# Conditional weight splitting on the vector engine, later weight gating on the tensor engine, and thinner cross-batch waits in the post-LN attention and FFN kernel

A Trainium2 kernel in raw Bass, reviewed for correctness before it was run.

## The reference

~~~python
import numpy as np
import jax
import jax.numpy as jnp
def _softmax(x, axis=-1):
    return jax.nn.softmax(x, axis=axis)
def _gelu(x):
    return jax.nn.gelu(x, approximate=True)
def _silu(x):
    return jax.nn.silu(x)
def _sigmoid(x):
    return jax.nn.sigmoid(x)
def _layernorm(x, axis=-1, eps=1e-05):
    m = jnp.mean(x, axis=axis, keepdims=True)
    v = jnp.var(x, axis=axis, keepdims=True)
    return (x - m) / jnp.sqrt(v + eps)
def _scatter_add(tgt, idx, src, axis=0):
    return tgt.at[idx].add(src)
def _segment_sum(src, seg, n):
    return jax.ops.segment_sum(src, seg, n)
kernel_name = 'mk_seq_postln_d1_jaxref_r4_934021'
def setup_inputs(seed: int=0):
    np.random.seed(seed)
    _w = jnp.asarray
    def _L0_attn_setup():
        import jax, jax.numpy as jnp
        import numpy as np
        B, T, D_MODEL = (2, 256, 256)
        H, DEPTH = (8, 5)
        DH = D_MODEL // H
        key = jax.random.key(seed)
        k_x, k_wp, k_bp, k_wv, k_wo = jax.random.split(key, 5)
        x = jax.random.normal(k_x, (B, T, D_MODEL), dtype=jnp.float32)
        Wp = jax.random.normal(k_wp, (D_MODEL, H * DEPTH), dtype=jnp.float32) * 0.02
        bp = jnp.zeros((H * DEPTH,), dtype=jnp.float32)
        Wv = jax.random.normal(k_wv, (D_MODEL, D_MODEL), dtype=jnp.float32) * 0.02
        Wo = jax.random.normal(k_wo, (D_MODEL, D_MODEL), dtype=jnp.float32) * 0.02
        return {'x': x, 'Wp': Wp, 'bp': bp, 'Wv': Wv, 'Wo': Wo}
    _L0_attn_in = _L0_attn_setup()
    def _L0_ffn_setup():
        import jax, jax.numpy as jnp
        import numpy as np
        DIM = 256
        HIDDEN = 768
        SCALE = 1.0 / 127.0
        def _dequant(w_int, dtype):
            return w_int.astype(dtype) * jnp.asarray(SCALE, dtype)
        key = jax.random.key(seed)
        k_x, k_g, k_u, k_d = jax.random.split(key, 4)
        x = jax.random.normal(k_x, (4, 512, DIM), dtype=jnp.float32)
        w_gate = jax.random.randint(k_g, (HIDDEN, DIM), -127, 128, dtype=jnp.int32)
        w_up = jax.random.randint(k_u, (HIDDEN, DIM), -127, 128, dtype=jnp.int32)
        w_down = jax.random.randint(k_d, (DIM, HIDDEN), -127, 128, dtype=jnp.int32)
        return {'x': x, 'w_gate': w_gate, 'w_up': w_up, 'w_down': w_down}
    _L0_ffn_in = _L0_ffn_setup()
    _d = {'L0_attn_x': _L0_attn_in['x'], 'L0_attn_Wp': _L0_attn_in['Wp'], 'L0_attn_bp': _L0_attn_in['bp'], 'L0_attn_Wv': _L0_attn_in['Wv'], 'L0_attn_Wo': _L0_attn_in['Wo'], 'L0_ffn_w_gate': _L0_ffn_in['w_gate'], 'L0_ffn_w_up': _L0_ffn_in['w_up'], 'L0_ffn_w_down': _L0_ffn_in['w_down']}
    _x0 = _d['L0_attn_x']
    _d['L0_attn_x'] = jax.random.normal(jax.random.fold_in(jax.random.key(seed), 1), (8, 1024, 256), dtype=_x0.dtype)
    del _x0
    return _d
def reference(L0_attn_x, L0_attn_Wp, L0_attn_bp, L0_attn_Wv, L0_attn_Wo, L0_ffn_w_gate, L0_ffn_w_up, L0_ffn_w_down):
    def _L0_attn_ref(x, Wp, bp, Wv, Wo):
        import jax, jax.numpy as jnp
        import numpy as np
        B, T, D_MODEL = (2, 256, 256)
        H, DEPTH = (8, 5)
        DH = D_MODEL // H
        Bx, Tx, d = x.shape
        paths = jax.nn.sigmoid(x @ Wp + bp)
        paths = paths.reshape(Bx, Tx, H, DEPTH).transpose(0, 2, 1, 3)
        pq = paths[:, :, :, None, :]
        pk = paths[:, :, None, :, :]
        agree = pq * pk + (1.0 - pq) * (1.0 - pk)
        sim = jnp.cumprod(agree, axis=-1).sum(axis=-1) / DEPTH
        mask = jnp.triu(jnp.ones((Tx, Tx), dtype=bool), k=1)
        sim = jnp.where(mask[None, None], -jnp.inf, sim)
        attn = jax.nn.softmax(sim, axis=-1)
        V = (x @ Wv).reshape(Bx, Tx, H, DH).transpose(0, 2, 1, 3)
        ctx = jnp.einsum('bhqk,bhkd->bhqd', attn, V)
        ctx = ctx.transpose(0, 2, 1, 3).reshape(Bx, Tx, d)
        return ctx @ Wo
    def _L0_ffn_ref(x, w_gate, w_up, w_down):
        import jax, jax.numpy as jnp
        import numpy as np
        DIM = 256
        HIDDEN = 768
        SCALE = 1.0 / 127.0
        def _dequant(w_int, dtype):
            return w_int.astype(dtype) * jnp.asarray(SCALE, dtype)
        wg = _dequant(w_gate, x.dtype)
        wu = _dequant(w_up, x.dtype)
        wd = _dequant(w_down, x.dtype)
        gate = jnp.einsum('bsd,hd->bsh', x, wg)
        up = jnp.einsum('bsd,hd->bsh', x, wu)
        h = jax.nn.silu(gate) * up
        return jnp.einsum('bsh,dh->bsd', h, wd)
    x = L0_attn_x
    x = _layernorm(x + _L0_attn_ref(x, L0_attn_Wp, L0_attn_bp, L0_attn_Wv, L0_attn_Wo), axis=-1)
    x = _layernorm(x + _L0_ffn_ref(x, L0_ffn_w_gate, L0_ffn_w_up, L0_ffn_w_down), axis=-1)
    return x
_drawn_inputs = setup_inputs
def setup_inputs(seed=0):
    import zlib
    import numpy as np
    out = dict(_drawn_inputs(seed))
    spreads = {'L0_attn_bp': (0.0, 0.8)}
    factors = {'L0_attn_Wp': 8.0, 'L0_attn_Wv': 4.439, 'L0_attn_Wo': 4.431}
    for name, (base, spread) in spreads.items():
        noise = np.random.default_rng([zlib.crc32(name.encode()), seed]).standard_normal(out[name].shape)
        drawn = base * np.exp(spread * noise) if base else spread * noise
        out[name] = jnp.asarray(drawn.astype(out[name].dtype))
    for name, factor in factors.items():
        out[name] = (out[name] * factor).astype(out[name].dtype)
    return out
~~~

## The kernel before

This version passed the check below.

~~~python
from contextlib import ExitStack
import concourse.bass as bass
from concourse import mybir
P = 128
ALU = mybir.AluOpType
ACT = mybir.ActivationFunctionType
AX = mybir.AxisListType
F32 = mybir.dt.float32
F16 = mybir.dt.float16
BF16 = mybir.dt.bfloat16
I32 = mybir.dt.int32
RMAX = bass.bass_isa.ReduceOp.max
DEPTH = 5
NF = 2 ** DEPTH
QUANT = 1.0 / 127.0
EPS = 1e-5
CH = 512
P_SLOTS = 3
LAG = 2
def bank_plan(names):
    plan, seen = {}, [0, 0]
    for n, name in enumerate(names):
        plan[name] = (n % 2, seen[n % 2])
        seen[n % 2] += 1
    return plan, seen
def seq_postln_kernel(nc, x, xT, Wp, bp, Wv, Wo, wgT, wuT, wdT, out):
    B, T, D = x.shape
    H = Wp.shape[1] // DEPTH
    DH = D // H
    F = wgT.shape[1]
    NT = T // P
    KD = D // P
    NG = H // 4
    NC = T // CH
    TC = CH // P
    M1 = F // P
    HD = H * DEPTH
    assert DH == 32 and NF == 32 and KD == 2 and NG == 2 and NC == 2
    CHUNKS = [(c, g) for c in range(NC) for g in range(NG)]
    STEPS = [(q, c, g, j) for q, (c, g) in enumerate(CHUNKS) for j in range(TC * (c + 1))]
    NS = len(STEPS)
    DIAG = [i for i, (q, c, g, j) in enumerate(STEPS) if j >= TC * c]
    LAST = {q: max(i for i, s in enumerate(STEPS) if s[0] == q) for q in range(len(CHUNKS))}
    NQ = len(CHUNKS)
    PAIR_USES = NS + NC * M1 // 2
    PRE = ["z"] + [f"v{n}" for n in range(NT // 2)] + [f"f{g}{c}" for g in range(NG) for c in range(NC)]
    SETUP = ["scale"]
    FIRST = SETUP + PRE
    TAIL = [f"d{c}{n}" for c in range(NC) for n in range(TC // 2)]
    WITH_NEXT = (["z", "o00", "o01", "x00", "x01"] + [f"v{n}" for n in range(NT // 2)] + ["o10", "o11"]
                 + [f"f{g}{c}" for g in range(NG) for c in range(NC)] + ["x10", "x11"] + TAIL)
    WITHOUT = ["o00", "o01", "x00", "x01", "o10", "o11", "x10", "x11"] + TAIL
    plan_first, n_first = bank_plan(FIRST)
    plan_next, n_next = bank_plan(WITH_NEXT)
    plan_last, _ = bank_plan(WITHOUT)
    with ExitStack() as ctx:
        def sb(name, shape, dt):
            return ctx.enter_context(nc.sbuf_tensor(name, shape, dt))
        def sem(name):
            return ctx.enter_context(nc.semaphore(name))
        xT_sb = sb("xT_sb", [P, KD, T], F32)
        x_sb = sb("x_sb", [P, NT, D], F32)
        v_sb = sb("v_sb", [P, NT, D], F32)
        z_sb = sb("z_sb", [P, NT, HD], F32)
        u_sb = sb("u_sb", [P, NT * H, DEPTH], F32)
        feat = sb("feat", [P, NT * H, NF], F32)
        phi_hi = sb("phi_hi", [P, NG, T], F16)
        phi_lo = sb("phi_lo", [P, NG, T], F16)
        key_stack = sb("key_stack", [P, H, T], F16)
        query_stack = sb("query_stack", [P, H, T], F16)
        probs = sb("probs", [P, P_SLOTS, 4, CH], F32)
        ctxT = sb("ctxT", [P, NG, CH], F32)
        ctx_raw = sb("ctx_raw", [P, CH], F32)
        den_raw = sb("den_raw", [P, CH], F32)
        den_inv = sb("den_inv", [P, CH], F32)
        x1 = sb("x1", [P, NT, D], F32)
        x1T_hi = sb("x1T_hi", [P, KD, T], F16)
        x1T_lo = sb("x1T_lo", [P, KD, T], F16)
        tanh_g = sb("tanh_g", [P, 2, CH], F32)
        gated = sb("gated", [P, 2, CH], F32)
        hid = sb("hid", [P, 2, CH], F32)
        hbuf = sb("hbuf", [P, 2 * NC * M1 * CH // 2], F32)
        half = NC * M1 * CH // 2
        hid_hi = hbuf[:, 0:half].bitcast(F16).rearrange("p (c m n) -> p c m n", c=NC, m=M1)
        hid_lo = hbuf[:, half:2 * half].bitcast(F16).rearrange("p (c m n) -> p c m n", c=NC, m=M1)
        WN = KD * F
        w_int = [hbuf[:, n * WN:(n + 1) * WN].bitcast(I32) for n in range(3)]
        w_rest = hbuf[:, 3 * WN:4 * WN]
        wv_sb = sb("wv_sb", [P, KD, D], F32)
        wp_sb = sb("wp_sb", [P, KD, HD], F32)
        bp_sb = sb("bp_sb", [P, HD], F32)
        wo_sb = sb("wo_sb", [P, KD, D], F32)
        w_parts = sb("w_parts", [P, 3, 3, WN], BF16)
        ident = sb("ident", [P, P], F32)
        ones = sb("ones", [P, 32], F32)
        scale_row = sb("scale_row", [1, P], F32)
        feat_scale = sb("feat_scale", [P, 1], F32)
        neg_half = sb("neg_half", [P, TC], F32)
        bn = sb("bn", [P, TC, 6], F32)
        mv = sb("mv", [P, TC, 2], F32)
        var_eps = sb("var_eps", [P, TC], F32)
        rstd = sb("rstd", [P, TC], F32)
        w_max = sb("w_max", [P, 4], F32)
        w_gmax = sb("w_gmax", [P, 4], F32)
        w_one = sb("w_one", [P, 2], F32)
        w_prod = sb("w_prod", [P, 1], F32)
        w_inv = sb("w_inv", [P, 1], F32)
        hid_scale = sb("hid_scale", [P, 1], F32)
        out_scale = sb("out_scale", [P, 1], F32)
        wide = sb("wide", [1, 1], I32)
        pair = [ctx.enter_context(nc.psum_tensor(f"pair{n}", [P, 2, CH], F32)) for n in range(2)]
        ctx_ps = ctx.enter_context(nc.psum_tensor("ctx_ps", [P, CH], F32))
        den_ps = ctx.enter_context(nc.psum_tensor("den_ps", [P, CH], F32))
        misc = [ctx.enter_context(nc.psum_tensor(f"misc{n}", [P, CH], F32)) for n in range(2)]
        xT_in = sem("xT_in")
        x_in = sem("x_in")
        weights_in = sem("weights_in")
        ints_in = sem("ints_in")
        stacks_in = sem("stacks_in")
        out_stored = sem("out_stored")
        ident_ready = sem("ident_ready")
        consts_ready = sem("consts_ready")
        scale_ready = sem("scale_ready")
        misc_filled = [sem(f"misc{n}_filled") for n in range(2)]
        misc_drained = [sem(f"misc{n}_drained") for n in range(2)]
        pair_filled = [sem(f"pair{n}_filled") for n in range(2)]
        pair_drained = [sem(f"pair{n}_drained") for n in range(2)]
        u_ready = sem("u_ready")
        feat_ready = sem("feat_ready")
        v_ready = sem("v_ready")
        phi_hi_ready = sem("phi_hi_ready")
        masked = sem("masked")
        pv_done = sem("pv_done")
        ctx_out = sem("ctx_out")
        den_out = sem("den_out")
        den_inv_ready = sem("den_inv_ready")
        ctxT_ready = sem("ctxT_ready")
        bn_ready = sem("bn_ready")
        mv_ready = sem("mv_ready")
        var_ready = sem("var_ready")
        rstd_ready = sem("rstd_ready")
        ln_done = sem("ln_done")
        x1T_hi_ready = sem("x1T_hi_ready")
        tanh_ready = sem("tanh_ready")
        gated_ready = sem("gated_ready")
        hid_hi_ready = sem("hid_hi_ready")
        hid_lo_ready = sem("hid_lo_ready")
        split_step = sem("split_step")
        w_max_ready = sem("w_max_ready")
        w_gmax_ready = sem("w_gmax_ready")
        ffn_scale_step = sem("ffn_scale_step")
        weights_split = sem("weights_split")
        def use(name, b, last=False):
            if b is None:
                return plan_first[name]
            k, n = (plan_last if last else plan_next)[name]
            return k, n_first[k] + b * n_next[k] + n
        x_v = x.rearrange("b (t p) d -> b p t d", p=P)
        xT_v = xT.rearrange("b (k p) t -> b p k t", p=P)
        out_v = out.rearrange("b (t p) d -> b p t d", p=P)
        block = ctx.enter_context(nc.Block())
        @block.sync
        def _(sp):
            def load_xT(b):
                sp.wait_ge(v_ready, (NT // 2) * b) if b is not 0 else None
                sp.dma_start(xT_sb[:, :, :], xT_v[b, :, :, :]).then_inc(xT_in, 16)
            def load_x(b):
                sp.dma_start(x_sb[:, :, :], x_v[b, :, :, :]).then_inc(x_in, 16)
            def stacks(b, it):
                for g in range(NG):
                    k, n = use(f"f{g}{NC - 1}", it)
                    sp.wait_ge(misc_drained[k], n + 1)
                    for q, (kp, qp) in enumerate([(phi_hi, phi_hi), (phi_hi, phi_lo),
                                                  (phi_lo, phi_hi), (phi_lo, phi_lo)]):
                        for stack, part in ((key_stack, kp), (query_stack, qp)):
                            for h in range(4):
                                sp.dma_start(stack[32 * q:32 * q + 32, 4 * g + h, :],
                                             part[32 * h:32 * h + 32, g, :]).then_inc(stacks_in, 16)
            load_xT(0)
            sp.dma_start(wp_sb[:, :, :], Wp.rearrange("(k p) n -> p k n", p=P)).then_inc(weights_in, 16)
            sp.dma_start(bp_sb[:, :], bp.rearrange("(a n) -> a n", a=1).partition_broadcast(P)).then_inc(weights_in, 16)
            sp.dma_start(wv_sb[:, :, :], Wv.rearrange("(k p) n -> p k n", p=P)).then_inc(weights_in, 16)
            sp.dma_start(wo_sb[:, :, :], Wo.rearrange("(k p) n -> p k n", p=P)).then_inc(weights_in, 16)
            load_x(0)
            for n, w in enumerate((wgT, wuT)):
                sp.dma_start(w_int[n].rearrange("p (k n) -> p k n", k=KD),
                             w.rearrange("(k p) n -> p k n", p=P)).then_inc(ints_in, 16)
            sp.dma_start(w_int[2].rearrange("p (m n) -> p m n", m=M1),
                         wdT.rearrange("(m p) n -> p m n", p=P)).then_inc(ints_in, 16)
            stacks(0, None)
            def batch(b, last):
                if not last:
                    load_xT(b + 1)
                    k, n = use("o11", b, last)
                    sp.wait_ge(misc_drained[k], n + 1)
                    load_x(b + 1)
                    stacks(b + 1, b)
                for c in range(NC):
                    sp.wait_ge(ln_done, 4 * TC * b + 2 * TC + TC * (c + 1))
                    sp.dma_start(out_v[b, :, TC * c:TC * (c + 1), :],
                                 x1[:, TC * c:TC * (c + 1), :]).then_inc(out_stored, 16)
            with sp.Fori(0, B - 1) as b:
                batch(b, False)
            batch(B - 1, True)
            sp.wait_ge(out_stored, 16 * NC * B)
        @block.gpsimd
        def _(pool):
            pool.memset(ident[:, :], 0.0).then_inc(ident_ready, 1)
            pool.memset(neg_half[:, :], -0.5).then_inc(consts_ready, 1)
            pool.memset(ones[:, :], 1.0).then_inc(consts_ready, 1)
            pool.wait_ge(ident_ready, 1)
            pool.affine_select(out=ident[:, :], in_=ident[:, :], compare_op=ALU.not_equal, fill=1.0,
                               base=0, pattern=[[-1, P]], channel_multiplier=1).then_inc(ident_ready, 1)
            pool.wait_ge(w_max_ready, 4)
            pool.partition_all_reduce(w_gmax[:, :], w_max[:, :], P, RMAX).then_inc(w_gmax_ready, 1)
            def mask(i, b):
                q, c, g, j = STEPS[i]
                off = P * j - CH * c
                steps_done = pool.compute_val(PAIR_USES * b + i + 1)
                pool.wait_ge(ident_ready, 2)
                pool.wait_ge(pair_drained[0], steps_done)
                pool.wait_ge(pair_drained[1], steps_done)
                tile = probs[:, i % P_SLOTS, :, off:off + P]
                pool.affine_select(out=tile, in_=tile, compare_op=ALU.is_ge, fill=0.0, base=0,
                                   pattern=[[0, 4], [1, P]], channel_multiplier=-1).then_inc(masked, 1)
            def rsqrt(n, b):
                pool.wait_ge(var_ready, 4 * b + n + 1)
                pool.tensor_tensor(rstd[:, :], var_eps[:, :], neg_half[:, :], ALU.pow).then_inc(rstd_ready, 1)
            def hidden_lo(c, m, b):
                n = c * M1 + m
                pool.wait_ge(hid_hi_ready, NC * M1 * b + n + 1)
                pool.tensor_tensor(hid_lo[:, c, m, :], hid[:, n % 2, :], hid_hi[:, c, m, :],
                                   ALU.subtract).then_inc(hid_lo_ready, 1)
            def batch(b, last):
                for i in range(NS):
                    if i in DIAG:
                        mask(i, b)
                    if i == LN_A0:
                        rsqrt(0, b)
                rsqrt(1, b)
                for c in range(NC):
                    for m in range(M1):
                        hidden_lo(c, m, b)
                for c in range(NC):
                    rsqrt(2 + c, b)
            with pool.Fori(0, B - 1) as b:
                batch(b, False)
            batch(B - 1, True)
        @block.scalar
        def _(act):
            def squash(it, b):
                k, n = use("z", it)
                act.wait_ge(misc_drained[k], n + 1)
                act.activation(u_sb[:, :, :].rearrange("p a d -> p (a d)"),
                               z_sb[:, :, :].rearrange("p t n -> p (t n)"),
                               ACT.Tanh, scale=0.5).then_inc(u_ready, 1)
            def values(it, b):
                for s in range(NT // 2):
                    k, n = use(f"v{s}", it)
                    act.wait_ge(misc_filled[k], n + 1)
                    act.activation(v_sb[:, 2 * s:2 * s + 2, :].rearrange("p t n -> p (t n)"),
                                   misc[k][:, :], ACT.Copy).then_inc(misc_drained[k], 1)
                    act.wait_ge(misc_drained[k], n + 1)
                    act.sem_inc(v_ready, 1)
            def phi_high(it, b):
                for g in range(NG):
                    for c in range(NC):
                        k, n = use(f"f{g}{c}", it)
                        act.wait_ge(misc_filled[k], n + 1)
                        if g == 0 and c == 0:
                            act.wait_ge(scale_ready, 1)
                            if it is not None:
                                act.wait_ge(stacks_in, 16 * 64 * b)
                        act.activation(phi_hi[:, g, CH * c:CH * (c + 1)], misc[k][:, :], ACT.Copy,
                                       scale=feat_scale[:, 0:1]).then_inc(phi_hi_ready, 1)
            def exps(i, b):
                q, c, g, j = STEPS[i]
                off = max(P * j - CH * c, 0)
                if i >= P_SLOTS or b is not 0:
                    act.wait_ge(pv_done, NS * b + max(i - P_SLOTS + 1, 0))
                for p in range(2):
                    act.wait_ge(pair_filled[p], PAIR_USES * b + i + 1)
                    act.activation(probs[:, i % P_SLOTS, 2 * p:2 * p + 2, off:CH],
                                   pair[p][:, :, off:CH], ACT.Exp).then_inc(pair_drained[p], 1)
            def x1_high(c, b, last):
                for k2 in range(KD):
                    k, n = use(f"x{c}{k2}", b, last)
                    act.wait_ge(misc_filled[k], n + 1)
                    act.activation(x1T_hi[:, k2, CH * c:CH * (c + 1)], misc[k][:, :],
                                   ACT.Copy).then_inc(x1T_hi_ready, 1)
            def gate_tanh(c, m, b):
                n = c * M1 + m
                act.wait_ge(pair_filled[n % 2], PAIR_USES * b + NS + n // 2 + 1)
                act.activation(tanh_g[:, n % 2, :], pair[n % 2][:, 0, :], ACT.Tanh,
                               scale=0.5 * QUANT).then_inc(tanh_ready, 1)
            def hidden_hi(c, m, b):
                n = c * M1 + m
                act.wait_ge(pair_drained[n % 2], PAIR_USES * b + NS + n // 2 + 1)
                act.activation(hid_hi[:, c, m, :], hid[:, n % 2, :], ACT.Copy).then_inc(hid_hi_ready, 1)
            squash(None, 0)
            values(None, 0)
            phi_high(None, 0)
            def batch(b, last):
                for i in range(NS):
                    exps(i, b)
                    if i == Z_AT and not last:
                        squash(b, b + 1)
                    if i == XT0_AT:
                        x1_high(0, b, last)
                if not last:
                    values(b, b + 1)
                    phi_high(b, b + 1)
                for n in range(NC * M1 + 1):
                    if n < NC * M1:
                        gate_tanh(n // M1, n % M1, b)
                    if n >= 1:
                        hidden_hi((n - 1) // M1, (n - 1) % M1, b)
                    if n == M1 - 2:
                        x1_high(1, b, last)
            with act.Fori(0, B - 1) as b:
                batch(b, False)
            batch(B - 1, True)
        @block.vector
        def _(dve):
            def bias_add(it, b):
                k, n = use("z", it)
                dve.wait_ge(misc_filled[k], n + 1)
                dve.tensor_tensor(z_sb[:, :, :], misc[k][:, 0:NT * HD].rearrange("p (t n) -> p t n", t=NT),
                                  bp_sb[:, :].rearrange("p (a n) -> p a n", a=1).to_broadcast([P, NT, HD]),
                                  ALU.add).then_inc(misc_drained[k], 1)
            def features(b, levels):
                for m in levels:
                    w = 2 ** m
                    if m == 0:
                        dve.wait_ge(u_ready, b + 1)
                    dve.wait_ge(feat_ready, DEPTH * b + m)
                    dve.tensor_tensor(feat[:, :, w:2 * w], feat[:, :, 0:w],
                                      u_sb[:, :, m:m + 1].to_broadcast([P, NT * H, w]),
                                      ALU.mult).then_inc(feat_ready, 1)
            def phi_low(it, b):
                for s in range(NG * NC):
                    g, c = divmod(s, NC)
                    k, n = use(f"f{g}{c}", it)
                    cols = slice(CH * c, CH * (c + 1))
                    dve.wait_ge(phi_hi_ready, NG * NC * b + s + 1)
                    dve.scalar_tensor_tensor(out=phi_lo[:, g, cols], in0=misc[k][:, :],
                                             scalar=feat_scale[:, 0:1], in1=phi_hi[:, g, cols],
                                             op0=ALU.mult, op1=ALU.subtract).then_inc(misc_drained[k], 1)
            def normalise(q, b):
                c, g = CHUNKS[q]
                dve.wait_ge(pv_done, NS * b + LAST[q] + 1)
                if q >= 1 or b is not 0:
                    dve.wait_ge(ctxT_ready, NQ * b + q)
                dve.tensor_copy(ctx_raw[:, :], ctx_ps[:, :]).then_inc(ctx_out, 1)
                dve.tensor_copy(den_raw[:, :], den_ps[:, :]).then_inc(den_out, 1)
                dve.wait_ge(den_out, NQ * b + q + 1)
                dve.reciprocal(den_inv[:, :], den_raw[:, :]).then_inc(den_inv_ready, 1)
                dve.wait_ge(den_inv_ready, NQ * b + q + 1)
                dve.wait_ge(ctx_out, NQ * b + q + 1)
                dve.tensor_tensor(ctxT[:, g, :], ctx_raw[:, :], den_inv[:, :], ALU.mult)\
                    .then_inc(ctxT_ready, 1)
            def residual(c, b, last):
                for s in range(TC // 2):
                    k, n = use(f"o{c}{s}", b, last)
                    t = TC * c + 2 * s
                    dve.wait_ge(misc_filled[k], n + 1)
                    if s == 0 and c == 0:
                        dve.wait_ge(x_in, 16 * (b + 1))
                        if b is not 0:
                            dve.wait_ge(out_stored, 16 * NC * b)
                    dve.tensor_tensor(x1[:, t:t + 2, :], misc[k][:, :].rearrange("p (t n) -> p t n", t=2),
                                      x_sb[:, t:t + 2, :], ALU.add).then_inc(misc_drained[k], 1)
            def ffn_residual(c, b, last):
                for s in range(TC // 2):
                    k, n = use(f"d{c}{s}", b, last)
                    t = TC * c + 2 * s
                    dve.wait_ge(misc_filled[k], n + 1)
                    dve.scalar_tensor_tensor(out=x1[:, t:t + 2, :].rearrange("p t n -> p (t n)"),
                                             in0=misc[k][:, :], scalar=out_scale[:, 0:1],
                                             in1=x1[:, t:t + 2, :].rearrange("p t n -> p (t n)"),
                                             op0=ALU.mult, op1=ALU.add).then_inc(misc_drained[k], 1)
            def ln_stats(kind, c, b, last):
                ln = NC * kind + c
                if ln >= 1 or b is not 0:
                    dve.wait_ge(ln_done, 4 * TC * b + TC * ln)
                for s in range(TC // 2):
                    k, n = use(f"{'od'[kind]}{c}{s}", b, last)
                    dve.wait_ge(misc_drained[k], n + 1)
                    for t in (2 * s, 2 * s + 1):
                        dve.bn_stats(bn[:, t, :], x1[:, TC * c + t, :]).then_inc(bn_ready, 1)
                rows_done = dve.compute_val(4 * TC * b + TC * (ln + 1))
                dve.wait_ge(weights_in, 16 * 4)
                dve.wait_ge(bn_ready, rows_done)
                for t in range(TC):
                    dve.bn_aggr(mv[:, t, :], bn[:, t, :]).then_inc(mv_ready, 1)
                dve.wait_ge(mv_ready, 4 * TC * b + TC * ln + TC)
                dve.tensor_scalar(var_eps[:, :], mv[:, :, 1], EPS, None, ALU.add).then_inc(var_ready, 1)
            def ln_apply(kind, c, b):
                ln = NC * kind + c
                dve.wait_ge(rstd_ready, 4 * b + ln + 1)
                for t in range(TC):
                    row = x1[:, TC * c + t, :]
                    dve.tensor_scalar(row, row, mv[:, t, 0:1], rstd[:, t:t + 1],
                                      ALU.subtract, ALU.mult).then_inc(ln_done, 1)
            def x1_low(c, b, last):
                for k2 in range(KD):
                    k, n = use(f"x{c}{k2}", b, last)
                    cols = slice(CH * c, CH * (c + 1))
                    dve.wait_ge(x1T_hi_ready, NC * KD * b + KD * c + k2 + 1)
                    dve.tensor_tensor(x1T_lo[:, k2, cols], misc[k][:, :], x1T_hi[:, k2, cols],
                                      ALU.subtract).then_inc(misc_drained[k], 1)
            def hidden(c, m, b):
                n = c * M1 + m
                p, s = n % 2, n % 2
                dve.wait_ge(tanh_ready, NC * M1 * b + n + 1)
                dve.wait_ge(pair_drained[p], PAIR_USES * b + NS + n // 2)
                dve.scalar_tensor_tensor(out=gated[:, s, :], in0=tanh_g[:, s, :], scalar=1.0,
                                         in1=pair[p][:, 0, :], op0=ALU.add, op1=ALU.mult)\
                    .then_inc(gated_ready, 1)
                dve.wait_ge(gated_ready, NC * M1 * b + n + 1)
                if n >= 2 or b is not 0:
                    dve.wait_ge(hid_lo_ready, NC * M1 * b + max(n - 1, 0))
                dve.scalar_tensor_tensor(out=hid[:, s, :], in0=gated[:, s, :], scalar=hid_scale[:, 0:1],
                                         in1=pair[p][:, 1, :], op0=ALU.mult, op1=ALU.mult)\
                    .then_inc(pair_drained[p], 1)
            dve.memset(feat[:, :, 0:1], 1.0)
            row = scale_row[:, :].rearrange("a (h f) -> a h f", h=4)
            for m in range(DEPTH + 1):
                c_m = sum(2.0 ** -l for l in range(max(m, 1), DEPTH + 1)) / DEPTH
                lo, hi = (0, 1) if m == 0 else (2 ** (m - 1), 2 ** m)
                ins = dve.memset(row[:, :, lo:hi], c_m ** 0.5)
            ins.then_inc(consts_ready, 1)
            k, n = use("scale", None)
            dve.wait_ge(misc_filled[k], n + 1)
            dve.tensor_copy(feat_scale[:, :], misc[k][:, 0:1]).then_inc(misc_drained[k], 1)
            dve.wait_ge(misc_drained[k], n + 1)
            dve.sem_inc(scale_ready, 1)
            dve.wait_ge(weights_in, 16 * 4)
            bias_add(None, 0)
            features(0, range(DEPTH))
            phi_low(None, 0)
            dve.wait_ge(ints_in, 16 * 3)
            step = 0
            def then(ins):
                nonlocal step
                step += 1
                ins.then_inc(split_step, 1)
                dve.wait_ge(split_step, step)
            for n in range(3):
                part = [w_parts[:, n, k, :] for k in range(3)]
                then(dve.tensor_copy(w_rest[:, :], w_int[n]))
                dve.tensor_reduce(w_max[:, n:n + 1], w_rest[:, :], AX.X, ALU.max,
                                  apply_absolute_value=True).then_inc(w_max_ready, 1)
                then(dve.tensor_copy(part[0], w_rest[:, :]))
                then(dve.tensor_tensor(w_rest[:, :], w_rest[:, :], part[0], ALU.subtract))
                then(dve.tensor_reduce(w_one[:, 0:1] if n == 0 else w_one[:, 1:2], w_rest[:, :], AX.X,
                                       ALU.max, apply_absolute_value=True))
                if n >= 1:
                    then(dve.tensor_tensor(w_one[:, 0:1], w_one[:, 0:1], w_one[:, 1:2], ALU.max))
                then(dve.tensor_copy(part[1], w_rest[:, :]))
                then(dve.tensor_tensor(w_rest[:, :], w_rest[:, :], part[1], ALU.subtract))
                then(dve.tensor_copy(part[2], w_rest[:, :]))
            dve.tensor_copy(w_max[:, 3:4], w_one[:, 0:1]).then_inc(w_max_ready, 1)
            dve.wait_ge(w_gmax_ready, 1)
            chain = 0
            def scaled(ins):
                nonlocal chain
                chain += 1
                ins.then_inc(ffn_scale_step, 1)
                dve.wait_ge(ffn_scale_step, chain)
            scaled(dve.tensor_scalar(w_one[:, :], w_gmax[:, 0:2], 1.0, None, ALU.max))
            scaled(dve.tensor_tensor(w_prod[:, :], w_one[:, 0:1], w_one[:, 1:2], ALU.mult))
            scaled(dve.reciprocal(w_inv[:, :], w_prod[:, :]))
            scaled(dve.tensor_scalar(hid_scale[:, :], w_inv[:, :], 0.25, None, ALU.mult))
            scaled(dve.tensor_scalar(out_scale[:, :], w_prod[:, :], 2.0 * QUANT ** 3, None, ALU.mult))
            dve.tensor_scalar(wide[:, :], w_gmax[0:1, 3:4], 0.0, None, ALU.is_gt).then_inc(weights_split, 1)
            def batch(b, last):
                for i in range(NS + LAG):
                    if i == Z_AT and not last:
                        bias_add(b, b + 1)
                    if not last and Z_AT < i <= Z_AT + DEPTH:
                        features(b + 1, [i - Z_AT - 1])
                    for q in range(NQ):
                        if i == LAST[q] + LAG:
                            normalise(q, b)
                    if i == LN_A0:
                        residual(0, b, last)
                        ln_stats(0, 0, b, last)
                    if i == LN_A0 + 1:
                        ln_apply(0, 0, b)
                    if i == XT0_AT:
                        x1_low(0, b, last)
                residual(1, b, last)
                ln_stats(0, 1, b, last)
                if not last:
                    phi_low(b, b + 1)
                ln_apply(0, 1, b)
                for n in range(NC * M1):
                    if n == M1 - 1:
                        x1_low(1, b, last)
                    hidden(n // M1, n % M1, b)
                for c in range(NC):
                    ffn_residual(c, b, last)
                    ln_stats(1, c, b, last)
                    ln_apply(1, c, b)
            with dve.Fori(0, B - 1) as b:
                batch(b, False)
            batch(B - 1, True)
        @block.tensor
        def _(pe):
            def claim(name, it, last=False):
                k, n = use(name, it, last)
                if n is not 0:
                    pe.wait_ge(misc_drained[k], n)
                return k
            def paths(it, b):
                k = claim("z", it)
                pe.wait_ge(xT_in, 16 * (b + 1))
                for t in range(NT):
                    for d in range(KD):
                        mm = pe.matmul(misc[k][:, t * HD:(t + 1) * HD], xT_sb[:, d, t * P:(t + 1) * P],
                                       wp_sb[:, d, :], start=(d == 0), stop=(d == KD - 1))
                mm.then_inc(misc_filled[k], 1)
            def values(it, b):
                for s in range(NT // 2):
                    k = claim(f"v{s}", it)
                    for t in (2 * s, 2 * s + 1):
                        for d in range(KD):
                            mm = pe.matmul(misc[k][:, (t % 2) * D:(t % 2 + 1) * D],
                                           xT_sb[:, d, t * P:(t + 1) * P], wv_sb[:, d, :],
                                           start=(d == 0), stop=(d == KD - 1))
                    mm.then_inc(misc_filled[k], 1)
            def turn_features(it, b):
                pe.wait_ge(feat_ready, DEPTH * (b + 1))
                tiles = feat[:, :, :].rearrange("p (t h) f -> p t (h f)", h=H)
                for g in range(NG):
                    for c in range(NC):
                        k = claim(f"f{g}{c}", it)
                        for t in range(TC):
                            mm = pe.transpose(misc[k][:, t * P:(t + 1) * P],
                                              tiles[:, TC * c + t, g * P:(g + 1) * P], ident[:, :])
                        mm.then_inc(misc_filled[k], 1)
            def scores(i, b):
                q, c, g, j = STEPS[i]
                off = max(P * j - CH * c, 0)
                if i == 0:
                    pe.wait_ge(stacks_in, 16 * 64 * (b + 1))
                for p in range(2):
                    if i >= 1 or b is not 0:
                        pe.wait_ge(pair_drained[p], PAIR_USES * b + i)
                    for s in range(2):
                        h = 4 * g + 2 * p + s
                        mm = pe.matmul(pair[p][:, s, off:CH], key_stack[:, h, P * j:P * (j + 1)],
                                       query_stack[:, h, CH * c + off:CH * (c + 1)], start=True, stop=True)
                    mm.then_inc(pair_filled[p], 1)
            def weigh(i, b):
                q, c, g, j = STEPS[i]
                off = max(P * j - CH * c, 0)
                first, final = j == 0, j == TC * (c + 1) - 1
                if i == 0:
                    pe.wait_ge(v_ready, (NT // 2) * (b + 1))
                for p in range(2):
                    pe.wait_ge(pair_drained[p], PAIR_USES * b + i + 1)
                if i in DIAG:
                    pe.wait_ge(masked, len(DIAG) * b + DIAG.index(i) + 1)
                for bank, taken in ((ctx_ps, ctx_out), (den_ps, den_out)):
                    if first and (q >= 1 or b is not 0):
                        pe.wait_ge(taken, NQ * b + q)
                    for s in range(4):
                        h = 4 * g + s
                        w = v_sb[:, j, 32 * h:32 * h + 32] if bank is ctx_ps else ones[:, :]
                        mm = pe.matmul(bank[32 * s:32 * s + 32, off:CH], w,
                                       probs[:, i % P_SLOTS, s, off:CH], start=first, stop=final)
                mm.then_inc(pv_done, 1)
            def project(c, b, last):
                pe.wait_ge(ctxT_ready, NQ * b + NG * (c + 1))
                for s in range(TC // 2):
                    k = claim(f"o{c}{s}", b, last)
                    for t in (2 * s, 2 * s + 1):
                        for g in range(NG):
                            mm = pe.matmul(misc[k][:, (t % 2) * D:(t % 2 + 1) * D],
                                           ctxT[:, g, t * P:(t + 1) * P], wo_sb[:, g, :],
                                           start=(g == 0), stop=(g == NG - 1))
                    mm.then_inc(misc_filled[k], 1)
            def turn_x1(c, b, last):
                pe.wait_ge(ln_done, 4 * TC * b + TC * (c + 1))
                for k2 in range(KD):
                    k = claim(f"x{c}{k2}", b, last)
                    for t in range(TC):
                        mm = pe.transpose(misc[k][:, t * P:(t + 1) * P],
                                          x1[:, TC * c + t, k2 * P:(k2 + 1) * P], ident[:, :])
                    mm.then_inc(misc_filled[k], 1)
            def gate_up(c, m, b, parts):
                n = c * M1 + m
                p = n % 2
                pe.wait_ge(pair_drained[p], PAIR_USES * b + NS + n // 2)
                for w in range(2):
                    terms = [(a, k, d) for k in range(parts) for d in range(KD) for a in (x1T_hi, x1T_lo)]
                    for s, (a, k, d) in enumerate(terms):
                        mm = pe.matmul(pair[p][:, w, :], w_parts[:, w, k, d * F + m * P:d * F + (m + 1) * P],
                                       a[:, d, CH * c:CH * (c + 1)], start=(s == 0), stop=(s == len(terms) - 1))
                mm.then_inc(pair_filled[p], 1)
            def down(c, b, last, parts):
                pe.wait_ge(hid_lo_ready, NC * M1 * b + M1 * (c + 1))
                for s in range(TC // 2):
                    k = claim(f"d{c}{s}", b, last)
                    for t in (2 * s, 2 * s + 1):
                        terms = [(a, w, m) for w in range(parts) for m in range(M1) for a in (hid_hi, hid_lo)]
                        for e, (a, w, m) in enumerate(terms):
                            mm = pe.matmul(misc[k][:, (t % 2) * D:(t % 2 + 1) * D],
                                           a[:, c, m, t * P:(t + 1) * P],
                                           w_parts[:, 2, w, m * D:(m + 1) * D],
                                           start=(e == 0), stop=(e == len(terms) - 1))
                    mm.then_inc(misc_filled[k], 1)
            def feed_forward(b, last, parts):
                for c in range(NC):
                    k, n = use(f"x{c}{KD - 1}", b, last)
                    if c == 1:
                        turn_x1(1, b, last)
                    pe.wait_ge(misc_drained[k], n + 1)
                    for m in range(M1):
                        gate_up(c, m, b, parts)
                for c in range(NC):
                    down(c, b, last, parts)
            pe.wait_ge(consts_ready, 3)
            pe.wait_ge(ident_ready, 2)
            k, n = use("scale", None)
            pe.matmul(misc[k][:, 0:1], scale_row[:, :], ones[0:1, 0:1], start=True, stop=True)\
                .then_inc(misc_filled[k], 1)
            pe.wait_ge(weights_in, 16 * 4)
            paths(None, 0)
            values(None, 0)
            turn_features(None, 0)
            pe.wait_ge(weights_split, 1)
            rest_left = pe.value_load(wide[0:1, 0:1], min_val=0, max_val=1)
            def batch(b, last):
                for i in range(NS + LAG):
                    if i < NS:
                        scores(i, b)
                    if i >= LAG:
                        weigh(i - LAG, b)
                    if i == Z_AT and not last:
                        paths(b, b + 1)
                    if i == LN_A0 - 1:
                        project(0, b, last)
                    if i == XT0_AT:
                        turn_x1(0, b, last)
                if not last:
                    values(b, b + 1)
                project(1, b, last)
                if not last:
                    turn_features(b, b + 1)
                with pe.If(rest_left == 0):
                    feed_forward(b, last, 1)
                with pe.Else():
                    feed_forward(b, last, 3)
            with pe.Fori(0, B - 1) as b:
                batch(b, False)
            batch(B - 1, True)
Z_AT = 5
LN_A0 = 13
XT0_AT = 18
_OUTS = [((8, 1024, 256), 'float32')]
def kernel(L0_attn_x, L0_attn_Wp, L0_attn_bp, L0_attn_Wv, L0_attn_Wo, L0_ffn_w_gate, L0_ffn_w_up, L0_ffn_w_down):
    import numpy as _np
    import concourse.bacc as _bacc
    from concourse import mybir as _mybir
    from concourse.bass_utils import run_bass_kernel_spmd as _run
    lay = {
        "x": L0_attn_x,
        "xT": _np.asarray(L0_attn_x).transpose(0, 2, 1),
        "Wp": L0_attn_Wp, "bp": L0_attn_bp, "Wv": L0_attn_Wv, "Wo": L0_attn_Wo,
        "wgT": _np.asarray(L0_ffn_w_gate).T, "wuT": _np.asarray(L0_ffn_w_up).T,
        "wdT": _np.asarray(L0_ffn_w_down).T,
    }
    nc = _bacc.Bacc("TRN2", target_bir_lowering=False, num_devices=1)
    arrays, args = {}, []
    for name, a in lay.items():
        a = _np.ascontiguousarray(a)
        arrays[f"in_{name}_dram"] = a
        args.append(nc.dram_tensor(f"in_{name}_dram", a.shape, _mybir.dt.from_np(a.dtype), kind="ExternalInput").ap())
    for i, (shape, dtype) in enumerate(_OUTS):
        dt = _mybir.dt.from_np(_np.dtype(dtype))
        args.append(nc.dram_tensor(f"out_{i}_dram", shape, dt, kind="ExternalOutput").ap())
    seq_postln_kernel(nc, *args)
    r = _run(nc, [arrays], core_ids=[0])
    return r.results[0]["out_0_dram"]
~~~

## The change

The change shortens the start of the kernel. The vector engine now always makes only the first bf16 part of each integer weight, and makes the second and third parts only if a remainder exists. The tensor engine begins attention for batch 0 without waiting for the weight split, and waits for it just before the feed-forward. Waits at the start of each later batch that other semaphore chains already imply are removed, and the load of `x` moves behind the output stores so that `x_in` also covers reuse of `x1`.

~~~diff
--- before.py
+++ after.py
@@ -101,8 +101,9 @@
         var_eps = sb("var_eps", [P, TC], F32)
         rstd = sb("rstd", [P, TC], F32)
         w_max = sb("w_max", [P, 4], F32)
         w_gmax = sb("w_gmax", [P, 4], F32)
+        rest_max = sb("rest_max", [P, 3], F32)
         w_one = sb("w_one", [P, 2], F32)
         w_prod = sb("w_prod", [P, 1], F32)
         w_inv = sb("w_inv", [P, 1], F32)
         hid_scale = sb("hid_scale", [P, 1], F32)
@@ -161,9 +162,8 @@
         block = ctx.enter_context(nc.Block())
         @block.sync
         def _(sp):
             def load_xT(b):
-                sp.wait_ge(v_ready, (NT // 2) * b) if b is not 0 else None
                 sp.dma_start(xT_sb[:, :, :], xT_v[b, :, :, :]).then_inc(xT_in, 16)
             def load_x(b):
                 sp.dma_start(x_sb[:, :, :], x_v[b, :, :, :]).then_inc(x_in, 16)
             def stacks(b, it):
@@ -189,17 +189,18 @@
                          wdT.rearrange("(m p) n -> p m n", p=P)).then_inc(ints_in, 16)
             stacks(0, None)
             def batch(b, last):
                 if not last:
+                    sp.wait_ge(v_ready, (NT // 2) * (b + 1))
                     load_xT(b + 1)
-                    k, n = use("o11", b, last)
-                    sp.wait_ge(misc_drained[k], n + 1)
-                    load_x(b + 1)
                     stacks(b + 1, b)
                 for c in range(NC):
                     sp.wait_ge(ln_done, 4 * TC * b + 2 * TC + TC * (c + 1))
                     sp.dma_start(out_v[b, :, TC * c:TC * (c + 1), :],
                                  x1[:, TC * c:TC * (c + 1), :]).then_inc(out_stored, 16)
+                if not last:
+                    sp.wait_ge(out_stored, 16 * NC * (b + 1))
+                    load_x(b + 1)
             with sp.Fori(0, B - 1) as b:
                 batch(b, False)
             batch(B - 1, True)
             sp.wait_ge(out_stored, 16 * NC * B)
@@ -275,10 +276,10 @@
                                        scale=feat_scale[:, 0:1]).then_inc(phi_hi_ready, 1)
             def exps(i, b):
                 q, c, g, j = STEPS[i]
                 off = max(P * j - CH * c, 0)
-                if i >= P_SLOTS or b is not 0:
-                    act.wait_ge(pv_done, NS * b + max(i - P_SLOTS + 1, 0))
+                if i >= P_SLOTS:
+                    act.wait_ge(pv_done, NS * b + i - P_SLOTS + 1)
                 for p in range(2):
                     act.wait_ge(pair_filled[p], PAIR_USES * b + i + 1)
                     act.activation(probs[:, i % P_SLOTS, 2 * p:2 * p + 2, off:CH],
                                    pair[p][:, :, off:CH], ACT.Exp).then_inc(pair_drained[p], 1)
@@ -348,9 +349,9 @@
                                              op0=ALU.mult, op1=ALU.subtract).then_inc(misc_drained[k], 1)
             def normalise(q, b):
                 c, g = CHUNKS[q]
                 dve.wait_ge(pv_done, NS * b + LAST[q] + 1)
-                if q >= 1 or b is not 0:
+                if q >= 1:
                     dve.wait_ge(ctxT_ready, NQ * b + q)
                 dve.tensor_copy(ctx_raw[:, :], ctx_ps[:, :]).then_inc(ctx_out, 1)
                 dve.tensor_copy(den_raw[:, :], den_ps[:, :]).then_inc(den_out, 1)
                 dve.wait_ge(den_out, NQ * b + q + 1)
@@ -365,10 +366,8 @@
                     t = TC * c + 2 * s
                     dve.wait_ge(misc_filled[k], n + 1)
                     if s == 0 and c == 0:
                         dve.wait_ge(x_in, 16 * (b + 1))
-                        if b is not 0:
-                            dve.wait_ge(out_stored, 16 * NC * b)
                     dve.tensor_tensor(x1[:, t:t + 2, :], misc[k][:, :].rearrange("p (t n) -> p t n", t=2),
                                       x_sb[:, t:t + 2, :], ALU.add).then_inc(misc_drained[k], 1)
             def ffn_residual(c, b, last):
                 for s in range(TC // 2):
@@ -380,9 +379,9 @@
                                              in1=x1[:, t:t + 2, :].rearrange("p t n -> p (t n)"),
                                              op0=ALU.mult, op1=ALU.add).then_inc(misc_drained[k], 1)
             def ln_stats(kind, c, b, last):
                 ln = NC * kind + c
-                if ln >= 1 or b is not 0:
+                if ln >= 1:
                     dve.wait_ge(ln_done, 4 * TC * b + TC * ln)
                 for s in range(TC // 2):
                     k, n = use(f"{'od'[kind]}{c}{s}", b, last)
                     dve.wait_ge(misc_drained[k], n + 1)
@@ -417,10 +416,10 @@
                 dve.scalar_tensor_tensor(out=gated[:, s, :], in0=tanh_g[:, s, :], scalar=1.0,
                                          in1=pair[p][:, 0, :], op0=ALU.add, op1=ALU.mult)\
                     .then_inc(gated_ready, 1)
                 dve.wait_ge(gated_ready, NC * M1 * b + n + 1)
-                if n >= 2 or b is not 0:
-                    dve.wait_ge(hid_lo_ready, NC * M1 * b + max(n - 1, 0))
+                if n >= 2:
+                    dve.wait_ge(hid_lo_ready, NC * M1 * b + n - 1)
                 dve.scalar_tensor_tensor(out=hid[:, s, :], in0=gated[:, s, :], scalar=hid_scale[:, 0:1],
                                          in1=pair[p][:, 1, :], op0=ALU.mult, op1=ALU.mult)\
                     .then_inc(pair_drained[p], 1)
             dve.memset(feat[:, :, 0:1], 1.0)
@@ -439,29 +438,20 @@
             bias_add(None, 0)
             features(0, range(DEPTH))
             phi_low(None, 0)
             dve.wait_ge(ints_in, 16 * 3)
-            step = 0
-            def then(ins):
-                nonlocal step
-                step += 1
-                ins.then_inc(split_step, 1)
-                dve.wait_ge(split_step, step)
             for n in range(3):
-                part = [w_parts[:, n, k, :] for k in range(3)]
-                then(dve.tensor_copy(w_rest[:, :], w_int[n]))
-                dve.tensor_reduce(w_max[:, n:n + 1], w_rest[:, :], AX.X, ALU.max,
+                dve.tensor_copy(w_parts[:, n, 0, :], w_int[n]).then_inc(split_step, 1)
+                dve.tensor_reduce(w_max[:, n:n + 1], w_int[n], AX.X, ALU.max,
                                   apply_absolute_value=True).then_inc(w_max_ready, 1)
-                then(dve.tensor_copy(part[0], w_rest[:, :]))
-                then(dve.tensor_tensor(w_rest[:, :], w_rest[:, :], part[0], ALU.subtract))
-                then(dve.tensor_reduce(w_one[:, 0:1] if n == 0 else w_one[:, 1:2], w_rest[:, :], AX.X,
-                                       ALU.max, apply_absolute_value=True))
-                if n >= 1:
-                    then(dve.tensor_tensor(w_one[:, 0:1], w_one[:, 0:1], w_one[:, 1:2], ALU.max))
-                then(dve.tensor_copy(part[1], w_rest[:, :]))
-                then(dve.tensor_tensor(w_rest[:, :], w_rest[:, :], part[1], ALU.subtract))
-                then(dve.tensor_copy(part[2], w_rest[:, :]))
-            dve.tensor_copy(w_max[:, 3:4], w_one[:, 0:1]).then_inc(w_max_ready, 1)
+                dve.wait_ge(split_step, 3 * n + 1)
+                dve.tensor_tensor(w_rest[:, :], w_int[n], w_parts[:, n, 0, :], ALU.subtract)\
+                    .then_inc(split_step, 1)
+                dve.wait_ge(split_step, 3 * n + 2)
+                dve.tensor_reduce(rest_max[:, n:n + 1], w_rest[:, :], AX.X, ALU.max,
+                                  apply_absolute_value=True).then_inc(split_step, 1)
+                dve.wait_ge(split_step, 3 * n + 3)
+            dve.tensor_reduce(w_max[:, 3:4], rest_max[:, :], AX.X, ALU.max).then_inc(w_max_ready, 1)
             dve.wait_ge(w_gmax_ready, 1)
             chain = 0
             def scaled(ins):
                 nonlocal chain
@@ -472,9 +462,25 @@
             scaled(dve.tensor_tensor(w_prod[:, :], w_one[:, 0:1], w_one[:, 1:2], ALU.mult))
             scaled(dve.reciprocal(w_inv[:, :], w_prod[:, :]))
             scaled(dve.tensor_scalar(hid_scale[:, :], w_inv[:, :], 0.25, None, ALU.mult))
             scaled(dve.tensor_scalar(out_scale[:, :], w_prod[:, :], 2.0 * QUANT ** 3, None, ALU.mult))
-            dve.tensor_scalar(wide[:, :], w_gmax[0:1, 3:4], 0.0, None, ALU.is_gt).then_inc(weights_split, 1)
+            scaled(dve.tensor_scalar(wide[:, :], w_gmax[0:1, 3:4], 0.0, None, ALU.is_gt))
+            rest_left = dve.value_load(wide[0:1, 0:1], min_val=0, max_val=1)
+            with dve.If(rest_left == 1):
+                steps = 9
+                for n in range(3):
+                    dve.tensor_tensor(w_rest[:, :], w_int[n], w_parts[:, n, 0, :], ALU.subtract)\
+                        .then_inc(split_step, 1)
+                    dve.wait_ge(split_step, steps + 4 * n + 1)
+                    dve.tensor_copy(w_parts[:, n, 1, :], w_rest[:, :]).then_inc(split_step, 1)
+                    dve.wait_ge(split_step, steps + 4 * n + 2)
+                    dve.tensor_tensor(w_rest[:, :], w_rest[:, :], w_parts[:, n, 1, :], ALU.subtract)\
+                        .then_inc(split_step, 1)
+                    dve.wait_ge(split_step, steps + 4 * n + 3)
+                    dve.tensor_copy(w_parts[:, n, 2, :], w_rest[:, :]).then_inc(split_step, 1)
+                    dve.wait_ge(split_step, steps + 4 * n + 4)
+            dve.end_ifs()
+            dve.tensor_copy(w_one[:, :], w_gmax[:, 0:2]).then_inc(weights_split, 1)
             def batch(b, last):
                 for i in range(NS + LAG):
                     if i == Z_AT and not last:
                         bias_add(b, b + 1)
@@ -509,9 +515,9 @@
         @block.tensor
         def _(pe):
             def claim(name, it, last=False):
                 k, n = use(name, it, last)
-                if n is not 0:
+                if it is not None or n > 0:
                     pe.wait_ge(misc_drained[k], n)
                 return k
             def paths(it, b):
                 k = claim("z", it)
@@ -545,9 +551,9 @@
                 off = max(P * j - CH * c, 0)
                 if i == 0:
                     pe.wait_ge(stacks_in, 16 * 64 * (b + 1))
                 for p in range(2):
-                    if i >= 1 or b is not 0:
+                    if i >= 1:
                         pe.wait_ge(pair_drained[p], PAIR_USES * b + i)
                     for s in range(2):
                         h = 4 * g + 2 * p + s
                         mm = pe.matmul(pair[p][:, s, off:CH], key_stack[:, h, P * j:P * (j + 1)],
@@ -563,9 +569,9 @@
                     pe.wait_ge(pair_drained[p], PAIR_USES * b + i + 1)
                 if i in DIAG:
                     pe.wait_ge(masked, len(DIAG) * b + DIAG.index(i) + 1)
                 for bank, taken in ((ctx_ps, ctx_out), (den_ps, den_out)):
-                    if first and (q >= 1 or b is not 0):
+                    if first and q >= 1:
                         pe.wait_ge(taken, NQ * b + q)
                     for s in range(4):
                         h = 4 * g + s
                         w = v_sb[:, j, 32 * h:32 * h + 32] if bank is ctx_ps else ones[:, :]
@@ -630,10 +636,8 @@
             pe.wait_ge(weights_in, 16 * 4)
             paths(None, 0)
             values(None, 0)
             turn_features(None, 0)
-            pe.wait_ge(weights_split, 1)
-            rest_left = pe.value_load(wide[0:1, 0:1], min_val=0, max_val=1)
             def batch(b, last):
                 for i in range(NS + LAG):
                     if i < NS:
                         scores(i, b)
@@ -649,8 +653,10 @@
                     values(b, b + 1)
                 project(1, b, last)
                 if not last:
                     turn_features(b, b + 1)
+                pe.wait_ge(weights_split, 1)
+                rest_left = pe.value_load(wide[0:1, 0:1], min_val=0, max_val=1)
                 with pe.If(rest_left == 0):
                     feed_forward(b, last, 1)
                 with pe.Else():
                     feed_forward(b, last, 3)
~~~

## The check

The check is the build for the chip, then a run in the instruction-level simulator with its race detector on. The run must end, and the outputs must be finite and agree with the reference within bounds. The ways it can end:

A. it passes
B. a data race: two accesses to the same memory (SBUF, PSUM or DRAM) that nothing orders, a PSUM bank conflict among them
C. a semaphore race: a wait that different increments can meet, or an increment or clear that is not ordered with a wait and can change what the wait sees
D. deadlock or hang: instructions wait on each other for ever, whether the build finds the cycle, the simulator stops, or the run times out
E. NaN or inf turns up in an output or on the way
F. wrong values: finite, but they differ from the reference by more than the check allows
G. a read of memory that was never written or still holds another tile's data, or an access out of bounds
H. the build refuses the kernel: no space, an operand or instruction that the hardware rules do not allow, or a check of the builder such as low-precision accumulation
I. the chip stops the program with an error

## The review, before the run

**Removed cross-batch waits (most risk).** Each one needs a replacement chain from batch b to b+1.

- `probs`, `exps` with i < 3: the last `pv_done` (24 per batch) feeds `normalise(3)`, then `ctxT_ready`, then `project(1)`. PE then fills the pairs, which ACT awaits in `gate_tanh` before the next `exps(0)`. Pool's masks reach PE through `masked`. Safe.
- `pair`, `scores(0)`: `hidden_hi` waits for `pair_drained`, `hidden_lo` waits for `hid_hi_ready`, and `down` for c=1 waits for `hid_lo_ready` at 12(b+1). PE has therefore seen every pair reader, and DVE's increments precede ACT's next ones. Safe.
- `ctx_ps`/`den_ps`, `weigh` with q=0: DVE waits for `ctx_out` and `den_out` before it raises `ctxT_ready`, and `project(1)` waits for 4(b+1). Safe.
- `ctx_raw`, `normalise(0)`: the same chain returns to DVE through `misc_filled` in `residual(1)`. Safe.
- `hid`, n = 0 and 1: `down` follows all 12 `hid_lo` operations, and DVE waits for `d10` and `d11`. Safe.
- `bn`/`mv`/`rstd`, ln=0: SP waits for `ln_done` at 16(b+1), stores, waits for `out_stored`, and loads x. DVE waits for `x_in` in `residual(0)` before `ln_stats`. Pool's next `rstd` write follows through `var_ready`. Safe.

**`x1` and `x_sb` reuse.** `sp.wait_ge(out_stored, 16 * NC * (b + 1))` precedes `load_x(b + 1)`. That is 32 per trip from two stores of 16, with both needed. `residual(0, b+1)` waits for `x_in` at 16(b+2), so its write of `x1` follows both stores. The old reads of `x_sb` precede `ln_done`, because `ln_stats` waits for `misc_drained`. No cycle: the stores of batch b need nothing from batch b+1's x.

**`stacks` without the `o11` wait.** It still waits for f01 and f11 to drain. Those transposes follow every score matmul of the batch on PE, so `key_stack` and `query_stack` are free. `phi_high` still waits for 1024(b+1) on `stacks_in`.

**`xT_sb`.** The wait moved from inside `load_xT` to its caller with the same value, 4(b+1).

**Weight split.** `split_step` rises by three per weight, and the waits are 3n+1, 3n+2 and 3n+3, ending at 9. `w_rest` is rewritten only after its reduce is awaited. `w_max_ready` receives 3+1 increments and Pool waits for 4. `wide` is ordered before DVE's own load by `scaled`, and before PE's by `weights_split`. The conditional branch would count from 9 in steps of four, up to 21.

The inputs are integers in ±127, exact in bf16, so the remainder is 0. The branch is skipped and `parts` is 1. Parts 1 and 2 of `w_parts` are never written, and never read.

**`hbuf` aliasing.** 4·1536 = 6144 words fits exactly. ACT first overwrites `w_int` after `pair_drained` from `hidden`, which DVE issues after the split. The `w_max` reduces also complete before `w_gmax_ready`.

**Early PE start.** In batch 0, PE waits separately for stacks, v, masks and misc drains, so it did not need the old `weights_split` edge. `feed_forward` still follows that wait. DVE's split needs only the integer loads and Pool's reduce, which precedes Pool's masks, so there is no circular wait.

**dtypes and space.** Int32 now goes straight into `tensor_reduce` with absolute value, and into a `tensor_tensor` with a bf16 second input. The Trainium skill's page "VectorE: DVE Perf Modes" says integer operands are converted to fp32 and are exact below 2^24. All outputs are fp32 or bf16, and the values match the previous version's. SBUF use is about 194 KiB per partition against roughly 208 usable; `rest_max` adds 12 bytes.

**Least trusted place.** `with dve.If(rest_left == 1)` without an Else, closed by `dve.end_ifs()`. No other line uses that call. The int32 absolute reduce, and subtracting an integer from a loop expression in `NS * b + i - P_SLOTS + 1`, are also new to the builder. A failure would most likely be a build refusal. Nothing in the code shows any of these to be illegal.

Chances: A 77%, B 5%, C 3%, D 3%, E 1%, F 2%, G 1%, H 7%, I 1%.

Forecast: A.

## The result

The version passed the check.

## Which parts matter

Each of these was run through the same check:

- the change without its part at lines 193 to 280 (from `load_xT(b + 1)`) of the kernel before: failed with a data race ("RaceCondition: Single-core race (core 0) / WRITE(x1) without proper synchronization with prior op READ(x1) that updates out_stored to 208, but this WRITE only waited on out_stored >= 192. The prior op is SDMA packets on HWDGE queue of SP (qSPDynamicHW) engines 0,1,2,3,4,5,6,7,8,9,10,11,12,13,14,15 (#547 on engine 0). / Prior Instruction I-224 :  SP DMACopy out=[dt.float32@out_0_dram_set:R[SP_tmp_222][[256, 128], [32768, 4], [1, 256]], R64[SP_bcreg1_lo:SP_bcreg1_hi]] in=[dt.float32@x1_set:[[2048, 128], [256, 4], [1, 256]], R64[SP_bcreg1_lo:SP_bcreg1_hi]] ")
- the change without its part at lines 421 to 463 (from `if n >= 2 or b is not 0:`) of the kernel before: passed the check
- the change without its part at lines 476 to 549 (from `dve.tensor_scalar(wide[:, :], w_gmax[0:1, 3:4], 0.0, None, ALU.is_gt).`) of the kernel before: passed the check

## Why

**`x1` between batches.** The old kernel made the vector engine wait for the stores itself, with `dve.wait_ge(out_stored, 16 * NC * b)`. The new one deletes that line and moves the order into the sync engine: after a batch's two stores it runs `sp.wait_ge(out_stored, 16 * NC * (b + 1))`, and only then `load_x(b + 1)`. `residual(0, ...)` waits for `dve.wait_ge(x_in, 16 * (b + 1))` before it writes `x1`. So a batch's first write of `x1` follows both stores of the batch before. NC is 2, so each trip adds 32, and the wait asks for all of it.

A run decides this place. With the part at lines 193 to 280 left out, the load goes back to the middle of the batch while the vector engine's own wait stays deleted. The detector then reports a write of `x1` against a store that "updates out_stored to 208, but this WRITE only waited on out_stored >= 192". Twelve stores make 192, so 208 is the thirteenth store, the first of batch 6. In that variant the load for batch 7 is queued after those twelve stores and before the thirteenth. This fits the 192, though the message does not say where that number came from. The same part also holds the v_ready wait placed before `load_xT(b + 1)`, the removal of the `o11` wait, and the edit of `exps`. The run does not test those separately.

**The other thinner waits.** Most of the `b is not 0` conditions guarded the first steps of a later batch. Longer chains replace them. For `pair`, `down` waits for `hid_lo_ready` at 12(b+1), which follows `hid_hi_ready`, which follows `pair_drained`. For `ctx_ps` and `den_ps`, `project(1, ...)` waits for `ctxT_ready` at 4(b+1), and the vector engine raises that only after waiting for `ctx_out` and `den_out`. For `hid`, the vector engine waits for `d10` and `d11`, and `down` fills those after all twelve `hidden_lo` results. The whole version passed with the race detector on. Two runs put some of these waits back (`hid` in one, `pair` in `scores` in the other) and also passed, so restoring them changed no outcome; that the check does not need them is shown by the whole version passing without them. A chain that does not cover the last access leaves the buffer unordered, as happened to `x1` in the run without lines 193 to 280. No run isolates each of these waits.

**The weight split.** Each weight adds three to `split_step`, waited on at 3n+1, 3n+2 and 3n+3, ending at 9. `w_max_ready` gets 3 + 1 increments for the gpsimd wait of 4. `wide` is finished before `weights_split` rises, because `scaled` waits for it first. Putting the old split back passed as well.

**The conditional.** The weights lie within ±127, which bf16 holds exactly, so the remainder is 0, `wide` is 0 and the branch is skipped. A run supports this. With lines 476 to 549 left out, no line writes parts 1 and 2 of `w_parts`, yet the check passed. Had the three-part path run, it would have read unwritten memory. So `feed_forward(b, last, 1)` is the path that ran.

**The tensor engine's later wait.** `pe.wait_ge(weights_split, 1)` now stands inside the batch, before `value_load` and `feed_forward`. No earlier step in the batch reads `w_parts` or `wide`. In batch 0 the vector engine finishes the split before its `normalise` calls. Apart from its own counters, the split waits for the integer loads and the gpsimd reduce, and that reduce comes before the masks in gpsimd's code. The vector engine's steps before the split need tensor-engine work that stands before batch 0. So no cycle closes.

**Not settled.** The taken branch, with its counts from 9 to 21, was built but not run with a non-zero remainder.

## On a chip

The pass says nothing about the skipped `with dve.If(rest_left == 1)` body or the three-part `feed_forward` path when they execute; this rests on the code and on the run without lines 476 to 549. How a chip treats the int32 inputs now fed to `tensor_reduce` and `tensor_tensor` was not run; the skill page on VectorE perf modes says only that integers are converted and exact below 2^24.

## The review in hindsight

The forecast was right. The step that a run bears out most directly is the `x1` chain: the review traced the two stores through `out_stored`, `load_x` and `x_in` to `residual`, with 32 per trip. The run that left out the reordered load failed at exactly that place, so the ordering matters and the reading was sound.

Of the claim that parts 1 and 2 are "never written, and never read", the second half is also backed by the run that removed the code writing them; the first half follows because both engines load the same `wide`.

One gap: under `hbuf` aliasing the review names only ACT's writes over the integer weights. `hid_lo`, written by gpsimd, covers `w_int[2]` and `w_rest`; its order comes from `pool.wait_ge(hid_hi_ready, ...)`, which the review did not cite there. The doubt about `dve.end_ifs()` was reasonable, and the build accepted the call.

## What to carry to other kernels

When a wait is deleted because another semaphore implies it, follow the whole chain from the last access in one trip to the first in the next, and check that the carrier shows the access it stands for to be complete, as a carrier issued after a wait for that completion does. Here a load could stand for the stores because it was placed after a wait for their full count; with the load issued earlier and the direct wait gone, the run reported a race. When work moves under a runtime condition, check which path the inputs take, because a pass says nothing about how the other one runs.
